# A change to a kernel

A Trainium2 kernel in raw Bass. Each change is traced through the code before it is run; then its result is given, and at the end why.

## The inputs

The reference program's inputs, by name, type and shape:

~~~text
x: float32 [12500, 64]
src: int32 [200000]
dst: int32 [200000]
edge_type_4: int32 [200000]
edge_weight: float32 [200000]
L0_gnn_W1: float32 [64, 64]
L0_gnn_b1: float32 [64]
L0_gnn_W2: float32 [64, 64]
L0_gnn_b2: float32 [64]
L1_gnn_W: float32 [4, 64, 64]
L1_gnn_b: float32 [4, 64]
L1_gnn_w_ih: float32 [192, 64]
L1_gnn_w_hh: float32 [192, 64]
L1_gnn_b_ih: float32 [192]
L1_gnn_b_hh: float32 [192]
L2_gnn_W1: float32 [64, 64]
L2_gnn_b1: float32 [64]
L2_gnn_W2: float32 [64, 64]
L2_gnn_b2: float32 [64]
L3_gnn_W: float32 [64, 128]
L3_gnn_b: float32 [64]
L3_gnn_gamma: float32 [64]
L3_gnn_beta: float32 [64]
~~~

## The kernel

This version passes the check below. Parts that the changes do not touch are left out, as marked.

~~~python
import math
from contextlib import ExitStack
import concourse.bass as bass
from concourse import mybir
F32 = mybir.dt.float32
I32 = mybir.dt.int32
BF16 = mybir.dt.bfloat16
ALU = mybir.AluOpType
ACT = mybir.ActivationFunctionType
AX_X = mybir.AxisListType.X
P = 128
N = 12500
E = 200000
D = 64
TYPES = 4
STEPS = 4
# ... lines 17 to 19 left out
NB = -(-N // P)
NBX = NB + 2 * CH
NCH = NB // CH
ROWS = -(-E // P)
VISITS = ROWS - 1 + NB
VT = -(-VISITS // P)
GRP = 10
HALF = GRP // 2
PITCH = D + 1
BANK = 512
GROUPS = VISITS // GRP
SPAN = GROUPS // 2
SLOTS = SPAN + NCH
PEEL = 6
RING = 30
RING_ROWS = RING * GRP
# ... lines 36 to 42 left out
GIN, GATED, MIXED, CONV, LAST, EDGE = 0, (1, 2, 3), 4, 5, 6, 7
WRITES_SUMS = {GIN: 0, 1: 0, 2: 0, 3: 0, MIXED: 4, CONV: 1}
SUMS_AT = [1]
for _n in range(EDGE):
    SUMS_AT.append(SUMS_AT[-1] + GROUPS + (SLOTS if _n in WRITES_SUMS else 0))
STAT_CH = 14
STAT = -(-GROUPS // STAT_CH) * STAT_CH
# ... lines 50 to 54 left out
HOLD = 4
TINY = 1e-20
FAR = 1 << 20
assert (GROUPS - 6) % HOLD == 0
assert GROUPS * GRP == VISITS and 2 * SPAN == GROUPS and SPAN % 2 == 1 and SLOTS % 2 == 0
assert NCH * CH == NB and BATCHES % 2 == 1 and RING % 2 == 0
assert all((k * BY_GRP[0]) >> BY_GRP[1] == k // GRP for k in range(ROWS + NB + 2 * GRP))
assert all((k * BY_SPAN[0]) >> BY_SPAN[1] == k // (2 * GRP) for k in range(VISITS))
assert all((k * BY_RING[0]) >> BY_RING[1] == k // RING_ROWS for k in range(ROWS))
def gnn_kernel(nc, x, dst_rows, src_cols, type_cols, row_ends, batch_ends, L0_W1, L0_b1, L0_W2, L0_b2, L1_Wt, L1_b,
               L1_wih, L1_whh, L1_bih, L1_bhh, L2_W1, L2_b1, L2_W2, L2_b2, L3_Wt, L3_b, L3_gamma, L3_beta, out):
    def dram(name, shape, dt):
        return nc.dram_tensor(name, shape, dt).ap()
    tab_gin = dram("tab_gin", [P * NBX, D], F32)
    tab_gated = [dram(f"tab_gated{i}", [P * NBX * TYPES, D], F32) for i in range(2)]
    tab_gcn = [dram(f"tab_gcn{i}", [P * NBX, D], F32) for i in range(2)]
    tab_edge = dram("tab_edge", [P * NBX, D], F32)
    x_gin = dram("x_gin", [P, NBX, D], F32)
    x_last = dram("x_last", [P, NBX, D], F32)
# ... lines 74 to 79 stand in the diff
        def sem(name):
            return ctx.enter_context(nc.semaphore(name))
        def sems(*names):
            return [sem(n) for n in names]
        def cut(t, at, shape):
            names = "abcd"[:len(shape)]
            lens = dict(zip(names[1:], shape[1:]))
            return t[:, at:at + math.prod(shape)].rearrange(f"p ({' '.join(names)}) -> p {' '.join(names)}", **lens)
        ps = ctx.enter_context(nc.psum_tensor("ps", [P, 8 * BANK], F32))
        RINGF = sb("RINGF", [P, RING_ROWS * PITCH])
        A = sb("A", [P, NBX * P])
        DLOC = sb("DLOC", [P, VT * P])
        IDX = sb("IDX", [P, VT * P], I32)
        IDX4 = sb("IDX4", [P, VT * P], I32)
        LISTS = sb("LISTS", [P, GROUPS * LPG], I32)
        OH = sb("OH", [P, 2, GRP, P])
        TEMP = sb("TEMP", [P, 4736])
# ... lines 97 to 101 left out
        IDENT = sb("IDENT", [P, P])
# ... lines 103 to 119 left out
        DUE = sb("DUE", [P, 2])
# ... lines 121 to 126 left out
        WG = sb("WG", [P, 4 * D])
        BG = sb("BG", [1, 2, 4 * D])
# ... lines 129 to 145 left out
        FIRST, CHUNK, FREE, LASTS, APART = (MORE[:, at:at + n] for at, n in (
            (0, GROUPS), (CHUNK_AT, SLOTS), (FREE_AT, BATCHES), (LAST_AT, 2), (APART_AT, SLOTS // 2)))
        PICK = cut(TEMP, 0, [2, CH, P])
        XG = cut(TEMP, 512, [2, CH * P])
        XT = cut(TEMP[0:PITCH, :], 1024, [2, CH * P])
        R1 = cut(TEMP[0:PITCH, :], 1536, [2, CH * P])
        RZ = cut(TEMP, 2048, [2, CH, P])
        NN = cut(TEMP, 2560, [2, CH, D])
        NEXT = cut(TEMP, 2816, [2, CH, D])
        DZ = cut(TEMP, 3072, [CH, D])
        CEN = cut(TEMP, 3200, [2, CH, D])
        SQ = cut(TEMP, 3456, [CH, D])
        TW = cut(TEMP, 3584, [2, CH * TYPES * D])
        LN = cut(TEMP, 4608, [2, 4, CH])
        OHf = OH[:, :, :, :].rearrange("p a u e -> p (a u e)")
        BELOW = cut(TEMP, 0, [NB, VT])
        EB = OHf[:, 0:VT * P].bitcast(I32).rearrange("p (g e) -> p g e", g=VT)
        DL16 = OHf[:, VT * P:VT * P + VT * P // 2].bitcast(BF16).rearrange("p (g e) -> p g e", g=VT)
        DVIS = cut(TEMP, 0, [VT, P])
        LOW = RINGF[:, NB * D:NB * D + VT * P].bitcast(I32)
        BLK = TEMP[0:1, 0:VT * P].bitcast(I32)
        VROW = TEMP[0:1, VT * P:VT * P + VISITS].bitcast(I32).rearrange("a (g u) -> a g u", u=GRP)
        KTMP = OHf[0:1, 0:VISITS].bitcast(I32).rearrange("a (g u) -> a g u", u=GRP)
        MASK = IDX4[:, :].bitcast(F32)
        AT = SLOT1
        OTS = cut(TEMP, 0, [2, GRP, P])
        DROW = TEMP[:, 2 * GRP * P:3 * GRP * P].bitcast(BF16).rearrange("p (h u e) -> p h u e", h=2, u=GRP)
        TOTALS = cut(TEMP, 3 * GRP * P, [2, P])
        JOINED, SQUARED = (OHf[:, k * 2 * GRP * D:(k + 1) * 2 * GRP * D].rearrange(
            "p (h u f) -> p h u f", h=2, u=GRP) for k in range(2))
        LOADED, MOVED = (cut(RINGF, k * 2 * GRP * D, [2, GRP, D]) for k in range(2))
        ACTED, REST = (cut(RINGF, (1 + k) * 4 * GRP * D, [HOLD, GRP, D]) for k in range(2))
        LOW16 = RINGF[:, 12 * GRP * D:14 * GRP * D].bitcast(BF16).rearrange("p (k u f) -> p k u f", k=HOLD, u=GRP)
# ... lines 179 to 185 stand in the diff
        ps_g = places[:, :, :, 0:HALF * PITCH].rearrange("p h a (u f) -> p h a u f", u=HALF)
        ps_u = places[:, :, :, 0:HALF * D].rearrange("p h a (u f) -> p h a u f", u=HALF)
        ps_ramp = [bank(2 * h)[:, BANK - P:BANK] for h in range(2)]
        ps_t, ps_t2 = bank(4)[:, 0:CH * P], bank(4)[:, CH * P:]
        ps_gate = [bank(5 + k).rearrange("p (c f) -> p c f", c=CH) for k in range(2)]
        ps_hid = [bank(5 + k)[0:D, 0:CH * P] for k in range(2)]
# ... lines 192 to 199 left out
        ends_in, x_in, w_in, typ_in, more_in = sems("ends_in", "x_in", "w_in", "typ_in", "more_in")
        iota_done, vnum_set, dve_done, below, totals, rows_known, rows_in = sems(
            "iota_done", "vnum_set", "dve_done", "below", "totals", "rows_known", "rows_in")
        cols_done, turned, tabled, blk_out, blk_in, loc_set, dloc_cast, dloc_out, due_set, due_turned = sems(
            "cols_done", "turned", "tabled", "blk_out", "blk_in", "loc_set", "dloc_cast", "dloc_out", "due_set",
            "due_turned")
        centred, squared, varred, rooted, normed, idx_set, table_out = sems(
            "centred", "squared", "varred", "rooted", "normed", "idx_set", "table_out")
        pool_go, pe_go, dve_go, act_go = sems("pool_go", "pe_go", "dve_go", "act_go")
        weights_set, root_deg, more_clear, at_in = sems("weights_set", "root_deg", "more_clear", "at_in")
        rows_gated = sems("rows_gated0", "rows_gated1")
        rows_other = sems("rows_other0", "rows_other1")
        onehot = sems("onehot0", "onehot1")
        batch_in, ring_free, product, sums, table_ready = sems(
            "batch_in", "ring_free", "product", "sums", "table_ready")
        s_picked, s_turned, s_copied, s_gated = sems("s_picked", "s_turned", "s_copied", "s_gated")
        s_relu, s_hidden, s_sig, s_pre, s_tanh, s_mix = sems(
            "s_relu", "s_hidden", "s_sig", "s_pre", "s_tanh", "s_mix")
        s_xs, s_sum, s_cen, s_sq, s_root, s_rstd, s_feat = sems(
            "s_xs", "s_sum", "s_cen", "s_sq", "s_root", "s_rstd", "s_feat")
        s_turned2, s_copied2, s_made, s_typed, s_conv = sems(
            "s_turned2", "s_copied2", "s_made", "s_typed", "s_conv")
        sent = sems("sent0", "sent1")
# ... lines 223 to 234 stand in the diff
            return (rows_gated, n - 1) if 1 <= n <= STEPS else (rows_other, max(0, n - STEPS))
        def positions(eng, span, *stages):
            def stages_at(p, i, r, tail):
                for lag, stage in stages:
                    odd = (r - lag) % 2
                    if isinstance(p, int):
                        if 0 <= p - lag < SLOTS:
                            stage(p - lag, odd, (p - lag) // 2, tail)
                    else:
                        stage(p - lag, odd, i + (r - lag - odd) // 2, tail)
            for p in range(PEEL):
                span(p)
                stages_at(p, p // 2, p % 2, False)
            with eng.Fori(PEEL // 2, SPAN // 2) as i:
                for r in range(2):
                    span(2 * i + r)
                    stages_at(2 * i + r, i, r, False)
            span(SPAN - 1)
            stages_at(SPAN - 1, SPAN // 2, 0, False)
            stages_at(SPAN, SPAN // 2, 1, True)
            with eng.Fori(SPAN // 2 + 1, SLOTS // 2) as i:
                for r in range(2):
                    stages_at(2 * i + r, i, r, True)
            for p in range(SLOTS, SLOTS + max(lag for lag, _ in stages)):
                stages_at(p, p // 2, p % 2, True)
        def groups_apart(eng, body):
            for h in range(2):
                body(h, h, 0)
            with eng.Fori(1, SPAN) as i:
                for h in range(2):
                    body(2 * i + h, h, i)
# ... lines 266 to 275 stand in the diff
        def group_cols(t, g):
            return t[:, bass.ds(g * GRP, GRP)]
        def chunk_of(t, c):
            return t[:, bass.ds(c, CH), :]
        def by_block(table, width):
            return table.rearrange("(p b t) f -> p b (t f)", p=P, b=NBX, t=width // D)
        @block.sync
        def _(sp):
# ... lines 284 to 312 left out
            for n in range(EDGE):
# ... lines 314 to 317 left out
                def free(b):
                    groups = sp.value_load(FREE[:, bass.ds(b - RING, 1)], min_val=1, max_val=GROUPS)
                    sp.wait_ge(product, n * GROUPS + groups)
                    sp.sem_inc(ring_free, 1)
                with sp.Fori(0, RING // 2 - 1) as i:
                    for h in range(2):
                        come(h, i * GRP + GRP)
                with sp.Fori(RING // 2 - 1, ODD_BATCHES - 1) as i:
# ... lines 326 to 336 left out
                if n == GIN:
                    sp.dma_start(AT.rearrange("a (g u) -> a g u", u=LPG)[:, :, 0:GRP],
                                 blk_dram.rearrange("g (a e) -> a (g e)", a=1)[:, 0:VISITS].rearrange(
                                     "a (g u) -> a g u", u=GRP)).then_inc(at_in, 16)
            def load_row(g, h):
                sp.dma_start(DROW[:, h, :, :].rearrange("p u e -> p (u e)"),
                             dloc_dram[bass.ds(g * GRP, GRP), :].rearrange("u e -> (u e)").partition_broadcast(P)
                             ).then_inc(drow_in[h], 16)
            def keep(g, h):
                sp.wait_ge(e_joined, g + 1)
                sp.dma_start(kept[:, bass.ds(g * GRP, GRP), :], JOINED[:, h, :, :]).then_inc(kept_out[h], 16)
            def load_and_keep(g, h):
# ... lines 349 to 354 stand in the diff
                load_row(h, h)
            with sp.Fori(1, SPAN) as i:
                for h in range(2):
                    load_and_keep(2 * i + h, h)
            for h in range(2):
                keep(GROUPS - 2 + h, h)
            for h in range(2):
                sp.wait_ge(kept_out[h], 16)
# ... lines 363 to 376 stand in the diff
                             ).then_inc(stored, 16)
            sp.wait_ge(stored, 32)
        @block.gpsimd
        def _(pool):
            kw = dict(allow_small_or_imprecise_dtypes=True)
            nc.gpsimd.iota(IOTAR[:, :], [[1, P]], base=0, channel_multiplier=0, **kw).then_inc(iota_done, 1)
            nc.gpsimd.iota(VIS[:, :], [[P, VT]], base=0, channel_multiplier=1, **kw).then_inc(iota_done, 1)
            nc.gpsimd.iota(BND[:, :], [[P, NB]], base=P, channel_multiplier=0, **kw).then_inc(iota_done, 1)
            nc.gpsimd.iota(IOB[:, :], [[1, NB]], base=1, channel_multiplier=0, **kw).then_inc(iota_done, 1)
            nc.gpsimd.iota(VROW, [[GRP, GROUPS], [1, GRP]], base=0, channel_multiplier=0).then_inc(vnum_set, 1)
            nc.gpsimd.iota(TWICE[:, :], [[CH, NCH]], base=-CH * NCH, channel_multiplier=0, **kw).then_inc(vnum_set, 1)
            nc.gpsimd.iota(TURN[:, :], [[1, NCH]], base=0, channel_multiplier=0).then_inc(vnum_set, 1)
            nc.gpsimd.iota(LASTROW[:, :], [[GRP, BATCHES]], base=GRP - 1, channel_multiplier=0).then_inc(vnum_set, 1)
            pool.wait_ge(rows_known, 1)
            for g in range(VT):
                nc.gpsimd.indirect_dma_start(
                    out=EB[:, g, :], out_offset=None, in_=dst_rows,
                    in_offset=bass.IndirectOffsetOnAxis(ap=TJ[:, g:g + 1], axis=0)).then_inc(rows_in, 16)
            def gather(n, table, index, pitch):
                rows, turn = rows_of(n)
                for b in range(BATCHES):
# ... lines 398 to 404 left out
                    elif b >= RING:
                        pool.wait_ge(e_joined, min(b - RING + REACH, GROUPS))
                        pool.sem_inc(pool_go, 1)
                    for k in range(b * GRP, min((b + 1) * GRP, ROWS)):
                        at = (k % RING_ROWS) * pitch
                        nc.gpsimd.indirect_dma_start(
                            out=RINGF[:, at:at + D], out_offset=None, in_=table,
                            in_offset=bass.IndirectOffsetOnAxis(ap=index[:, k:k + 1], axis=0)
# ... lines 413 to 423 left out
            pool.wait_ge(table_ready, 2 * CONV)
            gather(CONV, tab_gcn[0], IDX, D)
            pool.wait_ge(table_ready, 2 * LAST)
            gather(LAST, tab_gcn[1], IDX, D)
            pool.wait_ge(table_ready, 2 * EDGE)
            gather(EDGE, tab_edge, IDX, D)
            def low(g, k):
# ... lines 431 to 437 stand in the diff
                if later(g):
                    low(g - 1, (k + 3) % HOLD)
            groups_in_fours(split)(pool)
            low(GROUPS - 1, (GROUPS - 1) % HOLD)
        @block.scalar
        def _(act):
            act.wait_ge(centred, 1)
            nc.scalar.activation(SUMS, H[:, :, :], ACT.Square).then_inc(squared, 1)
            nc.scalar.copy(FEAT, X0).then_inc(x_held, 1)
# ... lines 447 to 450 left out
            nc.scalar.copy(DL16, DVIS).then_inc(dloc_cast, 1)
            act.wait_ge(turned, 1)
            nc.scalar.copy(DLOC[:, :], ps[:, 0:VT * P]).then_inc(tabled, 1)
            act.wait_ge(turned, 2)
            nc.scalar.copy(BT[:, :], bank(4)[0:VT, 0:P]).then_inc(tabled, 1)
            act.wait_ge(loc_set, 1)
            def no_groups(p):
                pass
            def copied(n, rows):
                def stage(s, odd, i, tail):
                    act.wait_ge(s_turned, n * SLOTS + s + 1)
                    if later(s, 2) or n:
                        act.wait_ge(s_gated, n * SLOTS + s - 1)
                    nc.scalar.copy(XG[0:rows, odd, :], ps_t[0:rows, :]).then_inc(s_copied, 1)
                return stage
            def copied2(n, func):
                def stage(s, odd, i, tail):
                    act.wait_ge(s_turned2, n * SLOTS + s + 1)
                    if later(s, 2) or n:
                        act.wait_ge(s_made, n * SLOTS + s - 1)
                    nc.scalar.activation(XT[0:D, odd, :], ps_t2[0:D, :], func).then_inc(s_copied2, 1)
                return stage
            def hidden(s, odd, i, tail):
                act.wait_ge(s_gated, s + 1)
                if later(s, 2):
                    act.wait_ge(s_hidden, s - 1)
                nc.scalar.activation(R1[0:D, odd, :], ps_hid[odd], ACT.Relu, bias=B01[:, 0:1]).then_inc(s_relu, 1)
# ... lines 478 to 496 left out
            def fetch(s, odd, i, tail):
                c = act.value_load(CHUNK[:, bass.ds(s, 1)], min_val=0, max_val=NB + CH)
                if later(s, 2):
                    act.wait_ge(s_xs, SLOTS + s - 1)
                nc.scalar.dma_start(XIN[:, odd, :, :], chunk_of(x_gin, c)).then_inc(x_come[odd], 16)
            def store(table, turn):
                def stage(s, odd, i, tail):
                    c = act.value_load(CHUNK[:, bass.ds(s, 1)], min_val=0, max_val=NB + CH)
# ... lines 505 to 507 left out
            def send(n, table, width, done, turn):
                def stage(s, odd, i, tail):
                    c = act.value_load(CHUNK[:, bass.ds(s, 1)], min_val=0, max_val=NB + CH)
                    act.wait_ge(done, turn * SLOTS + s + 1)
                    nc.scalar.dma_start(chunk_of(by_block(table, width), c),
                                        TW[:, odd, 0:CH * width].rearrange("p (c f) -> p c f", c=CH)
                                        ).then_inc(sent[odd], 16)
                return stage
            def typed(n):
                def stage(s, odd, i, tail):
                    act.wait_ge(s_made, n * SLOTS + s + 1)
                    if later(s, 2) or n:
                        act.wait_ge(sent[odd], n * (8 * SLOTS) + i * 16)
                    nc.scalar.copy(TW[:, odd, :], bank(7)).then_inc(s_typed, 1)
                return stage
            positions(act, no_groups, (1, hidden), (0, copied(GIN, D)), (4, typed(GIN)),
                      (4, send(GIN, tab_gated[1], TYPES * D, s_typed, GIN)), (3, copied2(GIN, ACT.Copy)), (2, root(0)),
                      (2, store(x_gin, 0)))
            act.wait_ge(sums, SUMS_AT[1])
            nc.scalar.activation(SB[:, :], CNT[:, :], ACT.Sqrt, bias=ONES[:, 0:1]).then_inc(root_deg, 1)
            for n in GATED:
                positions(act, no_groups, (1, gates(n)), (0, copied(n, P)), (1, bent(n)), (3, typed(n)),
                          (3, send(n, tab_gated[(n + 1) % 2], TYPES * D, s_typed, n)), (2, copied2(n, ACT.Copy)))
            for h in range(2):
                act.wait_ge(x_out[h], SLOTS // 2 * 16)
# ... lines 533 to 539 stand in the diff
                act.wait_ge(e_joined, g + 1)
                nc.scalar.activation(SQUARED[:, h, :, :], JOINED[:, h, :, :], ACT.Square).then_inc(e_squared, 1)
            for h in range(2):
                square(h, h)
            with act.Fori(1, SPAN) as i:
                for h in range(2):
# ... lines 546 to 549 left out
        def _(pe):
# ... lines 551 to 553 left out
            for k in range(2):
                ins = nc.tensor.matmul(bank(5)[0:1, k * P:(k + 1) * P], DUE[:, k:k + 1], IDENT[:, :], start=True,
                                       stop=True)
            ins.then_inc(due_turned, 1)
            pe.wait_ge(cols_done, 1)
            for g in range(VT):
                ins = nc.tensor.transpose(ps[:, g * P:(g + 1) * P], DVIS[:, g, :], IDENT[:, :])
            ins.then_inc(turned, 1)
            nc.tensor.transpose(bank(4)[0:VT, 0:P], BJ128[:, :], IDENT[:, :]).then_inc(turned, 1)
            def load_many(table, g, most):
                values = []
                for q in range(QUADS):
                    _, regs = nc.values_load_multi_w_load_instructions(
                        table[:, bass.ds(g * LPG + 4 * q, 4)], engines=[mybir.EngineType.PE], min_val=0,
                        max_val=most, skip_runtime_bounds_check_because="at most ten blocks in a group")
                    values += list(regs)
                return values[:GRP]
            def zero(base):
                for k in range(2):
                    nc.tensor.matmul(ps[:, base + k * BANK:base + k * BANK + HALF * PITCH], ZERO[:, 0:P],
                                     ZERO[:, 0:HALF * PITCH], start=True, stop=True)
            def accumulate(base, place, width, onehots_, rows_):
                return nc.tensor.matmul(ps[:, base:][:, bass.ds(place, width)], onehots_, rows_, start=False,
                                        stop=False, skip_group_check=True)
            def products(n, width, slots, pitch):
                def group(p, h):
                    g, base = 2 * p + h, 2 * BANK * h
                    at = load_many(LOC, g, BANK + (HALF - 1) * PITCH)
                    rows = load_many(slots, g, (RING_ROWS - 1) * pitch)
                    needed = pe.value_load(LOC[:, bass.ds(g * LPG + GRP, 1)], min_val=1, max_val=BATCHES)
                    pe.wait_ge(onehot[h], n * SPAN + p + 1)
                    pe.sem_inc(pe_go, 1)
                    zero(base)
                    pe.wait_ge(batch_in, n * BATCHES + needed)
                    for u in range(GRP):
                        ins = accumulate(base, at[u], width, OH[:, h, u, :], RINGF[:, bass.ds(rows[u], width)])
                    ins.then_inc(product, 1)
# ... lines 591 to 594 left out
            def turn(n, width, lag):
                def stage(s, odd, i, tail):
                    pe.wait_ge(s_picked, n * SLOTS + s + 1)
                    pe.sem_inc(pe_go, 1)
                    if later(s) or n:
                        pe.wait_ge(s_copied, n * SLOTS + s)
                        pe.sem_inc(pe_go, 1)
                    if later(s, lag + 1) or n:
                        pe.wait_ge(s_copied2, n * SLOTS + (max(0, s - lag) if isinstance(s, int) else s - lag))
                        pe.sem_inc(pe_go, 1)
                    for k in range(CH):
                        ins = nc.tensor.transpose(ps_t[0:width, k * P:(k + 1) * P], PICK[:, odd, k, 0:width],
                                                  IDENT[:, :])
                    ins.then_inc(s_turned, 1)
                return stage
            def turn2(n, lag=None):
                def stage(s, odd, i, tail):
                    pe.wait_ge(s_feat, n * SLOTS + s + 1)
                    pe.sem_inc(pe_go, 1)
                    if later(s) or n:
                        pe.wait_ge(s_copied2, n * SLOTS + s)
                        pe.sem_inc(pe_go, 1)
                    if lag is not None:
                        turns = min(s + lag + 1, SLOTS) if isinstance(s, int) else s + lag + 1
                        pe.wait_ge(s_copied, n * SLOTS + turns)
                        pe.sem_inc(pe_go, 1)
                    for k in range(CH):
                        ins = nc.tensor.transpose(ps_t2[0:D, k * P:(k + 1) * P], NEXT[:, odd, k, :], IDENT[:, :])
                    ins.then_inc(s_turned2, 1)
                return stage
            def hidden(s, odd, i, tail):
                pe.wait_ge(s_copied, s + 1)
                pe.sem_inc(pe_go, 1)
                if later(s, 2):
                    pe.wait_ge(s_xs, s - 1)
                    pe.sem_inc(pe_go, 1)
                nc.tensor.matmul(ps_hid[odd], W01[:, :], XG[0:D, odd, :], start=True, stop=True).then_inc(s_gated, 1)
            def mlp_out(s, odd, i, tail):
                pe.wait_ge(s_relu, s + 1)
                pe.sem_inc(pe_go, 1)
                for k in range(CH):
                    ins = nc.tensor.matmul(ps_x[odd][:, k, :], R1[:, odd, k * P:(k + 1) * P], W02[:, :], start=True,
                                           stop=True)
                ins.then_inc(s_hidden, 1)
            def gates(n):
                def stage(s, odd, i, tail):
                    pe.wait_ge(s_copied, n * SLOTS + s + 1)
                    pe.sem_inc(pe_go, 1)
# ... lines 643 to 646 left out
                    pe.sem_inc(pe_go, 1)
                    nc.tensor.matmul(bank(5 + odd), ONE16[:, :], BG3[:, :], start=True, stop=True)
                    for k in range(CH):
                        ins = nc.tensor.matmul(ps_gate[odd][:, k, :], XG[:, odd, k * P:(k + 1) * P], WG[:, :],
                                               start=False, stop=False, skip_group_check=True)
                    ins.then_inc(s_gated, 1)
                return stage
            def make(n, out_, rows, weights, done, turn_):
                def stage(s, odd, i, tail):
                    pe.wait_ge(s_copied2, n * SLOTS + s + 1)
                    pe.sem_inc(pe_go, 1)
                    if later(s) or turn_:
                        pe.wait_ge(done, turn_ * SLOTS + s)
                        pe.sem_inc(pe_go, 1)
                    for k in range(CH):
                        ins = nc.tensor.matmul(out_[:, k, :], XT[0:rows, odd, k * P:(k + 1) * P], weights,
                                               start=True, stop=True)
                    ins.then_inc(s_made, 1)
# ... lines 665 to 671 left out
            for n in GATED:
                positions(pe, products(n, D, SLOT, D), (1, gates(n)), (0, turn(n, P, 2)),
                          (3, make(n, ps_type, PITCH, WT[:, :], s_typed, n)), (2, turn2(n, 2)))
            positions(pe, products(MIXED, D, SLOT, D), (1, gates(MIXED)), (0, turn(MIXED, P, 3)),
                      (4, make(MIXED, ps_conv, D, W2[:, 0, :], s_conv, 0)), (3, turn2(MIXED, 3)))
            positions(pe, products(CONV, D, SLOT, D), (1, make(CONV, ps_conv, D, W2[:, 1, :], s_conv, 1)),
                      (0, turn2(CONV)))
            positions(pe, products(LAST, D, SLOT, D),
                      (2, make(LAST, ps_vu, D, W3[:, :, :].rearrange("p a f -> p (a f)"), s_conv, 2)),
                      (1, turn2(LAST)))
# ... lines 682 to 685 left out
            def pick_u(g, h):
                at = load_many(AT, g, (NB - 1) * P)
                pe.wait_ge(e_turned, g + 1)
                if later(g, 2):
                    pe.wait_ge(e_joined, g - 1)
                for u in range(GRP):
                    ins = nc.tensor.matmul(ps_u[:, h, u // HALF, u % HALF, :], OTS[:, h, u, :],
                                           Af[:, D:][:, bass.ds(at[u], D)], start=True, stop=True)
                ins.then_inc(e_picked, 1)
            def total_group(g, h):
                if not isinstance(g, int) or g < GROUPS - 1:
                    pick_u(g + 1, 1 - h)
                pe.wait_ge(e_squared, g + 1)
                for w, table in enumerate((JOINED, SQUARED)):
                    for u in range(0, GRP, 2):
                        ins = nc.tensor.matmul(ps_stat[w][:, bass.ds(2 * g, 2)],
                                               table[:, h, u:u + 2, :].rearrange("p u f -> p (u f)"),
                                               MASK[:, bass.ds(g * GRP + u, 2)], start=False, stop=False,
                                               skip_group_check=True)
                ins.then_inc(e_counted, 1)
            pick_u(0, 0)
            total_group(0, 0)
            with pe.Fori(0, SPAN - 1) as i:
                total_group(2 * i + 1, 1)
                total_group(2 * i + 2, 0)
            total_group(GROUPS - 1, 1)
            pe.wait_ge(stat_wide, 1)
            for w in range(2):
                for u in range(2):
                    ins = nc.tensor.matmul(ps[:, w * D:(w + 1) * D], TOTALS[:, w, :], IDENT[:, u * D:(u + 1) * D],
# ... lines 716 to 731 stand in the diff
        def _(dve):
            count = [0]
            def link(ins):
                count[0] += 1
                ins.then_inc(dve_done, 1)
                dve.wait_ge(dve_done, count[0])
# ... lines 738 to 751 left out
            V.tensor_scalar(IDENT[:, :], IOTAR[:, :], VIS[:, 0:1], None, ALU.is_equal)
            dve.wait_ge(ends_in, 16)
            link(V.tensor_copy(ENDF[:, :], ENDS[:, :]))
            link(V.tensor_tensor(BELOW[:, :, :], ENDF[:, :].unsqueeze(1).broadcast_to([P, NB, VT]),
                                 BND[:, :].unsqueeze(2).broadcast_to([P, NB, VT]), ALU.is_lt))
# ... lines 757 to 765 left out
            def over_f(t):
                return t[:, 0:NB].unsqueeze(2).broadcast_to([P, NB, D])
# ... lines 768 to 783 left out
            for g in range(VT):
                ins = V.tensor_scalar(DVIS[:, g, :], EB[:, g, :], BJ128[:, g:g + 1], None, ALU.subtract)
            ins.then_inc(cols_done, 1)
# ... lines 787 to 850 left out
            total, rest = BG[:, 0, :], BG[:, 1, :]
            link(V.tensor_tensor(total, total, rest, ALU.add))
            for part in range(3):
                one = BG3[32 * part:32 * part + 1, :].rearrange("a (k f) -> a k f", k=CH)
                link(V.tensor_copy(one, total.unsqueeze(1).broadcast_to([1, CH, 4 * D])))
                if part < 2:
                    link(V.tensor_copy(rest, one[:, 0, :]))
                    link(V.tensor_tensor(total, total, rest, ALU.subtract))
# ... lines 859 to 867 left out
            for h in range(2):
                V.tensor_copy(ps_ramp[h], IOTAR[:, :])
# ... lines 870 to 873 left out
            def onehots(g, h):
                cols = group_cols(DLOC, g)
                return V.tensor_tensor(OH[:, h, :, :], ps_ramp[h].unsqueeze(1).broadcast_to([P, GRP, P]),
                                       cols.unsqueeze(2).broadcast_to([P, GRP, P]), ALU.is_equal)
            def window(g):
                b = dve.value_load(FIRST[:, bass.ds(g, 1)], min_val=0, max_val=NB - GRP)
                return (A3[:, bass.ds(b, GRP), 0:D].rearrange("p (a u) f -> p a u f", a=2),
                        CNT[:, bass.ds(b, GRP)].rearrange("p (a u) -> p a u", a=2))
# ... lines 882 to 886 left out
            def summed(n, p, tail):
                return SUMS_AT[n] + (GROUPS if tail else 2 * p + 2) + written_before(n, p)
            def sum_edges(n):
                def span(p):
                    for h in range(2):
                        g = 2 * p + h
                        into, counts = window(g)
                        dve.wait_ge(product, n * GROUPS + g + 1)
                        dve.sem_inc(dve_go, 1)
                        dve.wait_ge(sums, summed(n, p, False) - 2 + h)
                        ins = V.tensor_tensor(into, into, ps_g[:, h, :, :, 0:D], ALU.add)
                        if n == GIN:
# ... lines 899 to 905 stand in the diff
            def chunk(s):
                return dve.value_load(CHUNK[:, bass.ds(s, 1)], min_val=0, max_val=NB + CH)
            def sums_of(c):
                return chunk_of(A3, c)[:, :, 0:D]
            def feat_of(c):
                return chunk_of(A3, c)[:, :, D:P]
            def pick(n, clear):
                def stage(s, odd, i, tail):
                    c = chunk(s)
                    if later(s, 2) or n:
                        dve.wait_ge(s_turned, n * SLOTS + s - 1)
                        dve.sem_inc(dve_go, 1)
                    dve.wait_ge(sums, summed(n, s, tail))
                    dve.sem_inc(dve_go, 1)
                    width = D if n == GIN else P
                    V.tensor_copy(PICK[:, odd, :, 0:width], chunk_of(A3, c)[:, :, 0:width]).then_inc(s_picked, 1)
                    if clear:
                        dve.wait_ge(s_picked, n * SLOTS + s + 1)
                        dve.sem_inc(dve_go, 1)
                        V.tensor_copy(sums_of(c), NONE[:, :, :]).then_inc(sums, 1)
                return stage
            def centre(turn, s, odd):
                at = turn * SLOTS + s
                dve.wait_ge(s_xs, at + 1)
                V.tensor_reduce(LN[:, odd, 0, :], XS[:, odd, :, :], AX_X, ALU.add).then_inc(s_sum, 1)
                dve.wait_ge(s_sum, at + 1)
                V.scalar_tensor_tensor(CEN[:, odd, :, :], LN[:, odd, 0, :].unsqueeze(2).broadcast_to([P, CH, D]),
                                       -1.0 / D, XS[:, odd, :, :], ALU.mult, ALU.add).then_inc(s_cen, 1)
            def scaled(n, turn, feat):
                def stage(s, odd, i, tail):
# ... lines 936 to 939 left out
                    dve.sem_inc(dve_go, 1)
                    by = LN[:, odd, 3, :].unsqueeze(2).broadcast_to([P, CH, D])
                    if feat:
                        V.scalar_tensor_tensor(into, CEN[:, odd, :, :], 0.0, by, ALU.max, ALU.mult)
                    if later(s, 2) or n:
                        dve.wait_ge(s_turned2, n * SLOTS + s - 1)
                        dve.sem_inc(dve_go, 1)
# ... lines 947 to 949 left out
            def after_mlp(s, odd, i, tail):
                held = feat_of(chunk(s))
                dve.wait_ge(s_hidden, s + 1)
                dve.sem_inc(dve_go, 1)
                if later(s, 2):
                    dve.wait_ge(x_out[odd], i * 16)
                    dve.sem_inc(dve_go, 1)
                V.scalar_tensor_tensor(XS[:, odd, :, :], ps_x[odd], 0.0, held, ALU.max, ALU.add).then_inc(s_xs, 1)
                centre(0, s, odd)
            def pre(n):
                def stage(s, odd, i, tail):
                    at = ((n - 1) * SLOTS + s) * 2
# ... lines 962 to 964 left out
                    dve.wait_ge(s_pre, at + 1)
# ... lines 966 to 968 left out
            def mixed(n, s, odd, feat, at):
# ... lines 970 to 972 left out
                dve.wait_ge(s_mix, at + 1)
                V.tensor_tensor(DZ, gate[:, :, D:2 * D], RZ[:, odd, :, D:2 * D], ALU.mult).then_inc(s_mix, 1)
                dve.wait_ge(s_mix, at + 2)
            def mix(n):
                def stage(s, odd, i, tail):
# ... lines 978 to 981 left out
                    dve.sem_inc(dve_go, 1)
                    V.tensor_tensor(NEXT[:, odd, :, :], DZ, ps_gate[odd][:, :, 0:D], ALU.add).then_inc(s_feat, 1)
                return stage
            def mix_last(s, odd, i, tail):
                feat, at = feat_of(chunk(s)), (STEPS - 1) * SLOTS * 2 + s * 3
                mixed(MIXED, s, odd, feat, at)
                V.tensor_tensor(CEN[:, odd, :, :], DZ, ps_gate[odd][:, :, 0:D], ALU.add).then_inc(s_mix, 1)
                dve.wait_ge(s_mix, at + 3)
                dve.sem_inc(dve_go, 1)
# ... lines 991 to 994 left out
                dve.sem_inc(dve_go, 1)
                V.tensor_copy(feat, XS[:, odd, :, :])
            def convolved(n, turn, lag):
                def stage(s, odd, i, tail):
# ... lines 999 to 1001 left out
                    dve.sem_inc(dve_go, 1)
                    dve.wait_ge(sent[odd], n * (8 * SLOTS) + i * 16)
                    dve.sem_inc(dve_go, 1)
                    dve.wait_ge(sums, SUMS_AT[n] + (GROUPS if tail else 2 * (s + lag) + 2) + s)
                    V.tensor_tensor(sums_of(c), ps_conv, by, ALU.mult).then_inc(sums, 1)
                    V.tensor_tensor(TW[:, odd, 0:CH * D].rearrange("p (c f) -> p c f", c=CH), ps_conv, by, ALU.mult
                                    ).then_inc(s_conv, 1)
                return stage
            def normal(c, to, k, ins_at):
                for b in range(CH):
                    ins = V.scalar_tensor_tensor(to[:, b:b + 1, :], A3[:, bass.ds(c + b, 1), 0:D],
                                                 DINV[:, bass.ds(c + b, 1)], ps_b[k].unsqueeze(1), ALU.mult, ALU.add)
                ins.then_inc(ins_at, 1)
            def conv_in(s, odd, i, tail):
                c = chunk(s)
                dve.wait_ge(sums, summed(CONV, s, tail))
                dve.sem_inc(dve_go, 1)
                dve.wait_ge(s_turned2, CONV * SLOTS + s - 1)
                dve.sem_inc(dve_go, 1)
                normal(c, NEXT[:, odd, :, :], 0, s_feat)
            def last_in(s, odd, i, tail):
                c = chunk(s)
                at = (STEPS - 1) * SLOTS * 2 + SLOTS * 3 + s
                dve.wait_ge(sums, summed(LAST, s, tail))
                dve.sem_inc(dve_go, 1)
                dve.wait_ge(s_feat, LAST * SLOTS + s - 1)
                dve.sem_inc(dve_go, 1)
                normal(c, CEN[:, odd, :, :], 1, s_mix)
                dve.wait_ge(s_mix, at + 1)
                dve.sem_inc(dve_go, 1)
# ... lines 1032 to 1034 left out
            def edge_out(s, odd, i, tail):
                c = chunk(s)
                dve.wait_ge(s_made, LAST * SLOTS + s + 1)
                dve.sem_inc(dve_go, 1)
                dve.wait_ge(sent[odd], LAST * (8 * SLOTS) + i * 16)
                V.tensor_copy(TW[:, odd, 0:CH * D].rearrange("p (c f) -> p c f", c=CH), ps_vu[:, :, 0:D])
                V.tensor_copy(feat_of(c), ps_vu[:, :, D:P]).then_inc(s_conv, 1)
            positions(dve, sum_edges(GIN), (0, pick(GIN, True)), (3, scaled(GIN, 0, True)), (2, after_mlp))
            for n in GATED:
                dve.wait_ge(s_feat, n * SLOTS)
                positions(dve, sum_edges(n), (0, pick(n, True)), (2, mix(n)), (1, pre(n)))
            dve.wait_ge(s_feat, MIXED * SLOTS)
            dve.wait_ge(root_deg, 1)
            link(V.reciprocal(DINV[:, :], SB[:, :]))
            positions(dve, sum_edges(MIXED), (0, pick(MIXED, False)), (3, scaled(MIXED, 1, False)), (2, mix_last),
                      (1, pre(MIXED)), (4, convolved(MIXED, 0, 4)))
            for k in range(2):
                link(V.tensor_copy(ps_b[k], BC[:, k, :]))
# ... lines 1053 to 1058 stand in the diff
            link(V.tensor_scalar(CNT[:, :], CNT[:, :], 1.0, None, ALU.max))
            link(V.reciprocal(CNT[:, :], CNT[:, :]))
            V.memset(SUMS, 0.0).then_inc(e_added, 1)
            def turned_onehots(g, h, i):
                dve.wait_ge(drow_in[h], i * 16 + 16)
                if later(g, 2):
                    dve.wait_ge(e_picked, g - 1)
                V.tensor_tensor(OTS[:, h, :, :], DROW[:, h, :, :], ps_lane.unsqueeze(1).broadcast_to([P, GRP, P]),
                                ALU.is_equal).then_inc(e_turned, 1)
            def load_rows(g):
                rows = []
                for q in range(QUADS):
                    _, regs = nc.values_load_multi_w_load_instructions(
                        SLOT[:, bass.ds(g * LPG + 4 * q, 4)], engines=[mybir.EngineType.DVE], min_val=0,
# ... lines 1073 to 1075 left out
            def join(g, h, i):
                rows = load_rows(g)
                needed = dve.value_load(LOC[:, bass.ds(g * LPG + GRP, 1)], min_val=1, max_val=BATCHES)
                dve.wait_ge(e_picked, g + 1)
                dve.sem_inc(dve_go, 1)
                if later(g, 2):
                    dve.wait_ge(kept_out[h], i * 16)
                    dve.sem_inc(dve_go, 1)
                    dve.wait_ge(e_counted, g - 1)
                    dve.sem_inc(dve_go, 1)
                dve.wait_ge(batch_in, EDGE * BATCHES + needed)
                for u in range(GRP):
                    ins = V.tensor_tensor(JOINED[:, h, u, :], RINGF[:, bass.ds(rows[u], D)],
                                          ps_u[:, h, u // HALF, u % HALF, :], ALU.add)
                ins.then_inc(e_joined, 1)
# ... lines 1091 to 1093 left out
            with dve.Fori(1, SPAN) as i:
# ... lines 1095 to 1098 left out
            join(GROUPS - 1, 1, SPAN - 1)
            bias, gamma, beta = (BC[:, k, :] for k in (2, 3, 4))
            dve.wait_ge(e_counted, GROUPS)
            parts = STAT // STAT_CH
            for w in range(2):
                for u in range(2):
                    at = (2 * w + u) * parts
                    link(V.tensor_reduce(SB[:, at:at + parts], ps_stat[w].rearrange(
                        "p (a b u) -> p a b u", b=STAT_CH, u=2)[:, :, :, u], AX_X, ALU.add))
                    link(V.tensor_reduce(SA[:, 2 * w + u:2 * w + u + 1], SB[:, at:at + parts], AX_X, ALU.add))
            for w in range(2):
                for u in range(2):
                    half = slice(u * D, (u + 1) * D)
                    link(V.tensor_copy(TOTALS[half, w, :], SA[half, 2 * w + u:2 * w + u + 1].broadcast_to([D, P])))
# ... lines 1113 to 1129 left out
            for h in range(2):
                dve.wait_ge(kept_out[h], SPAN * 16)
                dve.sem_inc(dve_go, 1)
            def edge_add(g, h):
                into, _ = window(g)
                dve.wait_ge(e_product, g + 1)
# ... lines 1136 to 1162 stand in the diff
            dve.wait_ge(e_added, GROUPS + 1)
            dve.sem_inc(dve_go, 1)
            dve.wait_ge(x3_in, 16)
            for k in range(2):
                half = slice(k * NB // 2, (k + 1) * NB // 2)
                link(V.tensor_tensor(SUMS[:, half, :], SUMS[:, half, :], FEAT[:, half, :], ALU.mult))
# ... lines 1169 to 1203 left out
~~~

## The check

Each version is built for the chip and then run in the instruction-level simulator with its race detector on. The run must end, and the outputs must be finite and agree with the reference within bounds. A version can fail by a data race, a semaphore race, a deadlock, NaN or inf, wrong values, a read of memory that it has not written, or a refusal by the build. The simulator fills memory that was never written with NaN and refuses most reads of bytes that still belong to an earlier tile. The race detector takes semaphore waits and drains, with what follows from them, as order. Queue order serves between TensorE's matmuls and transposes, except in the row-tile case below; on another engine it does not order a compute instruction's write after an earlier compute instruction's read, whatever the distance. It also counts as data races, when nothing orders them, two engines on one PSUM bank and 32-partition quadrant, reads included; two matmuls from different row tiles of one tiling mode into one bank and quadrant; and two Pool instructions in which different Q7 cores both read or both write the same 16 partitions, the cores being counted from each operand's start partition. A wait on an engine's compute instruction covers its earlier compute instructions. Most reads of SBUF or PSUM bytes last written under another tensor's name are refused, padding included.

## Change 1, to the kernel above

~~~diff
--- before.py
+++ after.py
@@ -74,6 +74,7 @@
     kept = dram("kept", [P, VISITS, D], F32)
     blk_dram = dram("blk_dram", [VT, P], I32)
     dloc_dram = dram("dloc_dram", [VT * P, P], BF16)
+    shorts = dram("shorts", [P, VISITS, P], BF16)
     with ExitStack() as ctx:
         def sb(name, shape, dt=F32):
             return ctx.enter_context(nc.sbuf_tensor(name, shape, dt))
@@ -179,7 +180,8 @@
         X3 = cut(RINGF, 14 * GRP * D, [NB, D])
         HIGH16, MID16 = (t.rearrange("p k u f -> p (k u f)").bitcast(BF16).rearrange(
             "p (k u f w) -> p k u f w", k=HOLD, u=GRP, w=2)[:, :, :, :, 1] for t in (ACTED, REST))
-        OH16 = OHf[:, 0:GRP * P].bitcast(BF16).rearrange("p (h u e) -> p h u e", h=2, u=GRP)
+        SHORT = TEMP[:, 1536:1536 + GRP * P].bitcast(BF16).rearrange("p (h u e) -> p h u e", h=2, u=GRP)
+        OH16 = OHf.bitcast(BF16).rearrange("p (k u e) -> p k u e", k=HOLD, u=GRP)
         def bank(k):
             return ps[:, k * BANK:(k + 1) * BANK]
         places = ps[:, 0:4 * BANK].rearrange("p (h a c) -> p h a c", h=2, a=2)
@@ -223,12 +225,14 @@
         x_come, x_out = sems("x_come0", "x_come1"), sems("x_out0", "x_out1")
         x3_in, x_held = sems("x3_in", "x_held")
         kept_out, kept_in, drow_in = (sems(f"{n}0", f"{n}1") for n in ("kept_out", "kept_in", "drow_in"))
+        short_out, short_in = sems("short_out0", "short_out1"), sems(*(f"short_in{k}" for k in range(HOLD)))
+        short_set = sem("short_set")
         stat_wide, stat_sum, stat_var, stat_root, mask_set = sems(
             "stat_wide", "stat_sum", "stat_var", "stat_root", "mask_set")
         e_turned, e_picked, e_joined, e_squared, e_counted = (
             sem(f"e_{n}") for n in ("turned", "picked", "joined", "squared", "counted"))
-        e_moved, e_acted, e_rest, e_low, e_onehot, e_product, e_added = (
-            sem(f"e_{n}") for n in ("moved", "acted", "rest", "low", "onehot", "product", "added"))
+        e_moved, e_acted, e_rest, e_low, e_product, e_added = (
+            sem(f"e_{n}") for n in ("moved", "acted", "rest", "low", "product", "added"))
         result, stored = sems("result", "stored")
         block = ctx.enter_context(nc.Block())
         def rows_of(n):
@@ -266,10 +270,11 @@
         def groups_in_fours(body):
             def of(eng):
                 for g in range(6):
-                    body(g, g % 2, g % HOLD, g // 2)
+                    body(g, g % 2, g % HOLD, g // 2, g // HOLD)
                 with eng.Fori(0, (GROUPS - 6) // HOLD) as j:
                     for r in range(HOLD):
-                        body(HOLD * j + 6 + r, r % 2, (6 + r) % HOLD, 2 * j + 3 + r // 2)
+                        body(HOLD * j + 6 + r, r % 2, (6 + r) % HOLD, 2 * j + 3 + r // 2,
+                             j + (6 + r) // HOLD)
             return of
         def later(v, least=1):
             return not isinstance(v, int) or v >= least
@@ -349,6 +354,8 @@
                 sp.wait_ge(e_turned, g - 1)
                 load_row(g, h)
                 keep(g - 2, h)
+            def load_short(g, k):
+                sp.dma_start(OH16[:, k, :, :], shorts[:, bass.ds(g * GRP, GRP), :]).then_inc(short_in[k], 16)
             for h in range(2):
                 sp.wait_ge(sent[h], EDGE * (8 * SLOTS))
             for h in range(2):
@@ -363,14 +370,20 @@
                 sp.dma_start(LOADED[:, h, :, :], kept[:, h * GRP:(h + 1) * GRP, :]).then_inc(kept_in[h], 16)
             for h in range(2):
                 sp.wait_ge(kept_out[h], SPAN * 16)
+            sp.wait_ge(e_counted, GROUPS)
+            for g in range(HOLD):
+                load_short(g, g)
             for h in range(2):
                 sp.wait_ge(x_out[h], SLOTS * 16)
             sp.dma_start(X3, x_last[:, 0:NB, :]).then_inc(x3_in, 16)
-            with sp.Fori(1, SPAN) as i:
-                for h in range(2):
-                    sp.wait_ge(e_moved, 2 * i + (h - 1))
-                    sp.dma_start(LOADED[:, h, :, :], kept[:, bass.ds((2 * i + h) * GRP, GRP), :]
-                                 ).then_inc(kept_in[h], 16)
+            def load_group(g, h, k, i, q):
+                if later(g, 2):
+                    sp.wait_ge(e_moved, g - 1)
+                    sp.dma_start(LOADED[:, h, :, :], kept[:, bass.ds(g * GRP, GRP), :]).then_inc(kept_in[h], 16)
+                if later(g, HOLD):
+                    sp.wait_ge(e_product, g - HOLD + 1)
+                    load_short(g, k)
+            groups_in_fours(load_group)(sp)
             for k in range(2):
                 sp.wait_ge(result, k + 1)
                 sp.dma_start(out[:, k * NB // 2:(k + 1) * NB // 2, :], X3[:, k * NB // 2:(k + 1) * NB // 2, :]
@@ -431,7 +444,7 @@
                 pool.wait_ge(e_rest, g + 1)
                 nc.gpsimd.tensor_tensor(LOW16[:, k, :, :], REST[:, k, :, :], MID16[:, k, :, :], ALU.subtract
                                         ).then_inc(e_low, 1)
-            def split(g, h, k, i):
+            def split(g, h, k, i, q):
                 pool.wait_ge(e_acted, g + 1)
                 nc.gpsimd.tensor_tensor(REST[:, k, :, :], ACTED[:, k, :, :], HIGH16[:, k, :, :], ALU.subtract
                                         ).then_inc(e_rest, 1)
@@ -533,7 +546,17 @@
             positions(act, no_groups, (3, root(1)), (1, gates(MIXED)), (0, copied(MIXED, P)),
                       (1, bent(MIXED)), (3, copied2(MIXED, ACT.Copy)), (0, fetch),
                       (4, send(MIXED, tab_gcn[0], D, s_conv, 0)))
-            positions(act, no_groups, (0, copied2(CONV, ACT.Relu)), (1, send(CONV, tab_gcn[1], D, s_conv, 1)))
+            def shorten(p):
+                for h in range(2):
+                    g = 2 * p + h
+                    act.wait_ge(onehot[h], CONV * SPAN + p + 1)
+                    if later(p, 1):
+                        act.wait_ge(short_out[h], p * 16)
+                    nc.scalar.activation(SHORT[:, h, :, :], OH[:, h, :, :], ACT.Copy).then_inc(short_set, 1)
+                    act.wait_ge(short_set, g + 1)
+                    nc.scalar.dma_start(shorts[:, bass.ds(g * GRP, GRP), :], SHORT[:, h, :, :]
+                                        ).then_inc(short_out[h], 16)
+            positions(act, shorten, (0, copied2(CONV, ACT.Relu)), (1, send(CONV, tab_gcn[1], D, s_conv, 1)))
             positions(act, no_groups, (1, copied2(LAST, ACT.Copy)), (0, root(2)), (0, store(x_last, 2)),
                       (2, send(LAST, tab_edge, D, s_conv, 2)))
             def square(g, h):
@@ -716,16 +739,19 @@
                                            start=u == 0, stop=u == 1)
             ins.then_inc(stat_sum, 1)
             pe.wait_ge(e_moved, 1)
-            def sum_group(g, h, k, i):
+            def sum_group(g, h, k, i, q):
                 base = 2 * BANK * h
                 at = load_many(LOC, g, BANK + (HALF - 1) * PITCH)
-                pe.wait_ge(e_onehot, g + 1)
+                pe.wait_ge(short_in[k], q * 16 + 16)
                 pe.sem_inc(pe_go, 1)
+                if later(g, 2):
+                    pe.wait_ge(e_added, g)
+                    pe.sem_inc(pe_go, 1)
                 zero(base)
                 pe.wait_ge(e_low, g + 1)
                 for u in range(GRP):
                     for part in (HIGH16[:, k, u, :], MID16[:, k, u, :], LOW16[:, k, u, :]):
-                        ins = accumulate(base, at[u], D, OH16[:, h, u, :], part)
+                        ins = accumulate(base, at[u], D, OH16[:, k, u, :], part)
                 ins.then_inc(e_product, 1)
             groups_in_fours(sum_group)(pe)
         @block.vector
@@ -899,7 +925,11 @@
                             ins = V.tensor_tensor(counts, counts, ps_g[:, h, :, :, D], ALU.add)
                         ins.then_inc(sums, 1)
                         if not isinstance(p, int) or p < SPAN - 1:
+                            if n == CONV:
+                                dve.wait_ge(short_set, g + 1)
                             onehots(g + 2, h).then_inc(onehot[h], 1)
+                if n == LAST:
+                    dve.wait_ge(short_set, GROUPS)
                 for h in range(2):
                     onehots(h, h).then_inc(onehot[h], 1)
                 return span
@@ -1053,6 +1083,9 @@
             positions(dve, sum_edges(CONV), (0, conv_in), (1, convolved(CONV, 1, 1)))
             positions(dve, sum_edges(LAST), (1, scaled(LAST, 2, False)), (0, last_in), (2, edge_out))
             dve.wait_ge(s_conv, 3 * SLOTS)
+            for h in range(2):
+                dve.sem_inc(dve_go, 1)
+                dve.wait_ge(short_out[h], SPAN * 16)
             V.tensor_copy(ps_lane, VIS[:, 0:1])
             link(V.tensor_scalar(MASK, DLOC[:, :], 0.0, None, ALU.is_ge))
             V.scalar_tensor_tensor(MASK, DLOC[:, :], P - 0.5, MASK, ALU.is_lt, ALU.mult).then_inc(mask_set, 1)
@@ -1136,27 +1169,21 @@
                 dve.sem_inc(dve_go, 1)
                 dve.wait_ge(e_added, g + 1)
                 V.tensor_tensor(into, into, ps_g[:, h, :, :, 0:D], ALU.add).then_inc(e_added, 1)
-            def short_onehots(g, h):
-                V.tensor_tensor(OH16[:, h, :, :], ps_ramp[h].unsqueeze(1).broadcast_to([P, GRP, P]),
-                                group_cols(DLOC, g).unsqueeze(2).broadcast_to([P, GRP, P]),
-                                ALU.is_equal).then_inc(e_onehot, 1)
             middle = ps_mid.unsqueeze(1).broadcast_to([P, GRP, D])
-            def sum_step(g, h, k, i):
+            def sum_step(g, h, k, i, q):
                 real = not isinstance(g, int) or g < GROUPS
                 if real:
                     dve.wait_ge(kept_in[h], i * 16 + 16)
                     V.tensor_tensor(MOVED[:, h, :, :], LOADED[:, h, :, :], middle, ALU.subtract).then_inc(e_moved, 1)
                 if later(g, 4):
                     edge_add(g - 4, h)
-                if later(g, 2):
-                    short_onehots(g - 2, h)
                 if real:
                     dve.wait_ge(e_moved, g + 1)
                     V.scalar_tensor_tensor(ACTED[:, k, :, :], MOVED[:, h, :, :], SLOPE, MOVED[:, h, :, :], ALU.mult,
                                            ALU.max).then_inc(e_acted, 1)
             groups_in_fours(sum_step)(dve)
             for g in range(GROUPS, GROUPS + 2):
-                sum_step(g, g % 2, g % HOLD, 0)
+                sum_step(g, g % 2, g % HOLD, 0, 0)
             link(V.tensor_tensor(FEAT, ST[:, S_SCALE:S_SCALE + 1, :].broadcast_to([P, NB, D]), over_f(CNT), ALU.mult))
             for h in range(2):
                 edge_add(GROUPS - 2 + h, h)
~~~

### Trace

1. The diff, hunk by hunk.
 - A DRAM tensor `shorts` [P, VISITS, P] bf16 is added.
 - `SHORT` is a bf16 view of TEMP from float 1536. `OH16` grows from two slots to four over all of `OHf`.
 - `short_out` x2, `short_in` x4 and `short_set` are added. `e_onehot` goes.
 - `groups_in_fours` passes a fifth argument `q`.
 - SP gains `load_short`, four early loads after `e_counted`, and `load_group` in place of the old loop.
 - Pool's `split` changes its signature only.
 - ScalarE gains `shorten` in the CONV pass.
 - PE's `sum_group` waits on `short_in[k]` and `e_added`, and indexes OH16 by `k`.
 - DVE waits on `short_set` in CONV and before LAST, and on `short_out` after `s_conv` reaches 3*SLOTS. `short_onehots` goes.

2. Constants. NB = 98 and ROWS = 1563, so VISITS = 1562+98 = 1660, VT = 13, GROUPS = 166 and SPAN = 83. TW has CH*256 floats per half, its two halves span 3584 to 4608, so CH = 2, NCH = 49 and SLOTS = 132. OHf has 2560 floats = 5120 bf16 = 4*10*128, so OH16 fits. SHORT takes 1280 floats, 1536 to 2816, which is 2*10*128 bf16. No SBUF is added.

3. Are the onehot counts right for `act.wait_ge(onehot[h], CONV * SPAN + p + 1)`? `sum_edges(n)` issues one per h when called, and 82 more come from the spans, so there are 83 per pass. At p = 0 the value is 416, given by the first onehot of CONV; at p = 82 it is 498, given by span 81. The activation reads fp32 OH and writes bf16 SBUF, which is legal.

4. Can DVE overwrite OH while ScalarE reads it? Before `onehots(g + 2, h)` DVE waits for `short_set >= g + 1`. For g = 0 that is 1, for g = 80 it is 81. Before LAST's `onehots(h, h)` it waits for 166. Closed. PE's reads were already covered by `product`.

5. Does this deadlock? DVE span p needs shorten(p), after ScalarE's position p-1: `copied2` of p-1 and `send` of p-2. Those need PE's turn2 p-1 and DVE's `convolved` p-2, both in position p-1. No cycle. The wait `short_out[h] >= p*16` is met by the DMAs of the previous p, one in flight per semaphore.

6. Is TEMP 1536..2816 free in CONV? R1 is 1536..2048, RZ 2048..2560, NN 2560..2816. These serve GIN and the gated or MIXED stages. DVE's first CONV onehot follows its `mixed` reads and its waits for the ScalarE results, so waiting on it orders earlier users. CONV and LAST use XT (1024..1536), NEXT (2816..3072), CEN (3200..3456), SQ (3456..3584), LN and TW, all outside SHORT. Within these two passes there is no overlap.

7. Who takes those bytes next? OTS is TEMP 0..2560, written by DVE after the two `short_out[h] >= SPAN * 16` waits, so it is covered. DROW is `TEMP[:, 2 * GRP * P:3 * GRP * P]`, 2560..3840, written by SP's DMA `load_row`. Its half h = 0 is floats 2560..3200; half h = 1 is 3200..3840. SHORT's half h = 1 is floats 2176..2816. So DROW[0] and SHORT[1] share 2560..2816.

8. Is `load_row(0, 0)` ordered after the last DMA that reads SHORT[1]? That DMA is the one issued by ScalarE for g = 165 in `shorten(82)`, whose completion takes `short_out[1]` to 83*16 = 1328. ScalarE's own largest wait is 82*16 = 1312. The only wait for 1328 is DVE's, after `s_conv` reaches 3*SLOTS = 396. SP, before `load_row(h, h)`, has `sp.wait_ge(sent[h], EDGE * (8 * SLOTS))`, which is 7392. That is reached by the LAST sends, issued once `s_conv` has risen. SP does not wait for anything DVE does after its `short_out` waits; its e_turned waits begin only with `load_and_keep` at g = 2.

9. Does any other chain reach it? SP's earlier `product` waits lead to onehot and then to `short_set`, an increment of the ScalarE activation that filled SHORT. It orders the write of SHORT but not the DMA's read of it. `sent` counts later DMAs of the same ScalarE queue. The Trainium skill, in its DMA page, says completion is not FIFO per issuing engine and names the completion semaphore as the ordering an author has. The omitted SP, PE and DVE lines are untouched by the diff and cannot name the new `short_out`. The last SHORT[1] read and the DROW[0] write therefore have no ordering wait. In time the DMA is issued a whole pass earlier, so values would very likely be right.

10. Is `shorts` written before SP reads it? `load_short` follows `kept_out >= SPAN*16` and `e_counted >= GROUPS`, which rest on DVE joins that follow DVE's `short_out` waits. Ordered. OH16 overwrites JOINED and SQUARED, whose last readers are the kept DMAs, ScalarE's squares and PE's counts, all covered.

11. The `q` counts: g = 0..3 need 16, g = 4, 5 need 32. In the loop j = 0, r = 0, g = 6: q = 1, needs 32; r = 2, g = 8: q = 2, needs 48. At g = 165, j = 39, r = 3: q = 41, needs 672. Each equals (g//4 + 1)*16. A reload at g waits for `e_product >= g - 3`, meaning group g-4 is done. Correct.

12. PSUM: removing `e_onehot` removed the order of edge_add(g-2) before `zero(base)`. `e_added >= g` replaces it: the memset gives 1 and adds 0..g-2 give g-1, total g. For g = 2 that is 2, so the first add is done. The cycle test: PE g needs DVE's sum_step(g+2), which needs SP's load of g+2, behind load_group(g+1) with `e_product >= g-2`, satisfied by PE g-3. It moves on. ACTED[k] is still guarded by edge_add(g-4).

13. The new counts, slots and PSUM waits hold. The fault found is the pair in step 8: a ScalarE-issued DMA read of TEMP 2560..2816 against SP's DROW load there, with only waits on other DMAs between. It is met at the start of the edge pass, before any output. The forecast is a data race; the doubt is whether the detector takes same-queue DMA completion as order.

Verdict before the run: it fails with a data race (chance of passing: 24 in 100).

### Result

The version passed the check. It also gave the right result on a Trainium2 chip.

## Why change 1 passed

A near version failed with a semaphore race:

~~~text
SemaphoreRace: PE (I-72591) waits for semaphore $186 short_in0 >= 16, which can be met by SP (I-1014) (incremented it to 16) and also by SP (I-1016) (incremented it to 32): on hardware the wait may pass after either.
~~~

From that version to this one (the hunks that bear on the fault; 8 others are left out):

~~~diff
--- before.py
+++ after.py
@@ -227,5 +226,5 @@
         x3_in, x_held = sems("x3_in", "x_held")
         kept_out, kept_in, drow_in = (sems(f"{n}0", f"{n}1") for n in ("kept_out", "kept_in", "drow_in"))
-        short_out, short_in = (sems(f"{n}0", f"{n}1") for n in ("short_out", "short_in"))
+        short_out, short_in = sems("short_out0", "short_out1"), sems(*(f"short_in{k}" for k in range(HOLD)))
         short_set = sem("short_set")
         stat_wide, stat_sum, stat_var, stat_root, mask_set = sems(
@@ -272,8 +271,9 @@
             def of(eng):
                 for g in range(6):
-                    body(g, g % 2, g % HOLD, g // 2)
+                    body(g, g % 2, g % HOLD, g // 2, g // HOLD)
                 with eng.Fori(0, (GROUPS - 6) // HOLD) as j:
                     for r in range(HOLD):
-                        body(HOLD * j + 6 + r, r % 2, (6 + r) % HOLD, 2 * j + 3 + r // 2)
+                        body(HOLD * j + 6 + r, r % 2, (6 + r) % HOLD, 2 * j + 3 + r // 2,
+                             j + (6 + r) // HOLD)
             return of
         def later(v, least=1):
@@ -355,6 +355,6 @@
                 load_row(g, h)
                 keep(g - 2, h)
-            def load_short(g, h, k):
-                sp.dma_start(OH8[:, k, :, :], shorts[:, bass.ds(g * GRP, GRP), :]).then_inc(short_in[h], 16)
+            def load_short(g, k):
+                sp.dma_start(OH16[:, k, :, :], shorts[:, bass.ds(g * GRP, GRP), :]).then_inc(short_in[k], 16)
             for h in range(2):
                 sp.wait_ge(sent[h], EDGE * (8 * SLOTS))
@@ -373,9 +373,9 @@
             sp.wait_ge(e_counted, GROUPS)
             for g in range(HOLD):
-                load_short(g, g % 2, g)
+                load_short(g, g)
             for h in range(2):
                 sp.wait_ge(x_out[h], SLOTS * 16)
             sp.dma_start(X3, x_last[:, 0:NB, :]).then_inc(x3_in, 16)
-            def load_group(g, h, k, i):
+            def load_group(g, h, k, i, q):
                 if later(g, 2):
                     sp.wait_ge(e_moved, g - 1)
@@ -383,5 +383,5 @@
                 if later(g, HOLD):
                     sp.wait_ge(e_product, g - HOLD + 1)
-                    load_short(g, h, k)
+                    load_short(g, k)
             groups_in_fours(load_group)(sp)
             for k in range(2):
@@ -740,8 +740,8 @@
             ins.then_inc(stat_sum, 1)
             pe.wait_ge(e_moved, 1)
-            def sum_group(g, h, k, i):
+            def sum_group(g, h, k, i, q):
                 base = 2 * BANK * h
                 at = load_many(LOC, g, BANK + (HALF - 1) * PITCH)
-                pe.wait_ge(short_in[h], i * 16 + 16)
+                pe.wait_ge(short_in[k], q * 16 + 16)
                 pe.sem_inc(pe_go, 1)
                 if later(g, 2):
~~~

The four early `load_short(g, g)` are the risky place: SP issues them with no wait between them. In the near version, loads 0 and 2 both raised `short_in[0]`. The message's I-1014 and I-1016 are likely those two, and the PE wait for 16 could be met by increments of either.

Here `short_in[k]` has one semaphore per slot. The next load of slot k waits for `sp.wait_ge(e_product, g - HOLD + 1)`. For g = 4 that is 1, so PE group 0 has already passed its wait on `short_in[0]` at 16. For g = 165 it is 162, and PE needs 41*16+16 = 672. The DMA page of the Trainium skill states the rule, one semaphore per in-flight slot, and the message reports a case that breaks it.

The overlap of `SHORT[:, 1]` with `DROW[:, 0]` at TEMP floats 2560 to 2816 is real. ScalarE issues the last SHORT read before its LAST sends, and SP waits for `sent[h]` at 7392. All these DMAs have 128 partitions as their slowest dim, so they use the same 16 engines and one queue. The same page says that when a later descriptor completes there, an earlier one has finished reading. Only a read needed protection. That the detector credits this rule is likely; no message shows it.

The trace in hindsight. Step 9 went wrong at its conclusion: "The last SHORT[1] read and the DROW[0] write therefore have no ordering wait." What it says of `short_set` is true, but it dismissed `sent` because completion is not FIFO, and so assumed that the loose order of writes also applies to reads. The Trainium skill's DMA page limits it: within one queue of one engine, a completed later descriptor guarantees that earlier ones have finished reading. The page's non-FIFO example has a later k = 1 DMA. Here `SHORT` and `TW` both span 128 partitions, so k = 16 for both. `sp.wait_ge(sent[h], EDGE * (8 * SLOTS))` therefore covers the read. Step 8's counts and its account of the waits are true, but the pair it describes is no fault, so step 13's fault and the forecast of a data race are false.

Step 11 recounts correctly, but checks only values and reuse of the slot. It never asks whether two loads in flight share a semaphore, the question the near version fails. The four unguarded early loads on four `short_in` semaphores answer it.

To carry over. When DMAs are prefetched several slots deep, check that each increment a wait does not count is ordered after that wait or after the increments that the wait counts; a semaphore per slot, with its next load held until the consumer has passed the earlier wait, is one way. When a buffer read by a DMA is reused, check whether a completed later DMA on the same queue and the same engines already covers that read.
